# A change to a kernel

A Trainium2 kernel in raw Bass. Each change is traced through the code before it is run; then its result is given, and at the end why.

## The kernel

This version passes the check below. Parts that the changes do not touch are left out, as marked.

~~~python
import concourse.bass as bass
from concourse import mybir
from contextlib import ExitStack
F32 = mybir.dt.float32
F32R = mybir.dt.float32r
BF16 = mybir.dt.bfloat16
I32 = mybir.dt.int32
ALU = mybir.AluOpType
ACT = mybir.ActivationFunctionType
AX = mybir.AxisListType
P = 128
S = 1024
D = 512
NT = S // P
ND = D // P
BANK = 512
NHALF = S // BANK
# ... lines 18 to 21 left out
PAIRS = H // 2
# ... lines 23 to 25 left out
INNER = 1792
NI = INNER // P
RANK = 4
RIGHT = 2 * INNER + D
SIDES = RIGHT + 2 * D + INNER
HD = 16
# ... lines 32 to 34 left out
def wait(engine, semaphore, value):
    if isinstance(value, int) and value <= 0:
        return
    engine.wait_ge(semaphore, value)
class Semaphores:
    def __init__(self, nc, name):
        self.nc, self.name, self.taken = nc, name, []
# ... lines 42 to 47 left out
def norm_block(nc, name, x, hT, ident, project=None, out_dram=None, x_dram=None, scalar_work=None, vector_work=None,
               sync_work=None, projected=None, sync_first=None, sync_each=None, pool_work=None, following=None):
    with ExitStack() as ctx:
        sem = lambda n: ctx.enter_context(nc.semaphore(f"{name}_{n}"))
        sb = lambda n, s, d=F32: ctx.enter_context(nc.sbuf_tensor(f"{name}_{n}", s, d))
        var_ready, std_ready, dve_done = sem("var_ready"), sem("std_ready"), sem("dve_done")
        if project is not None:
            y_ready, y_used = projected or sem("y_ready"), sem("y_used")
# ... lines 56 to 64 left out
        py = [ctx.enter_context(nc.psum_tensor(f"{name}_py{i}", [P, D], F32)) for i in range(2)]
# ... lines 66 to 70 left out
        block = ctx.enter_context(nc.Block())
# ... lines 72 to 75 left out
            def _(sp):
                for n, (first, end) in enumerate(x_tiles):
                    sp.dma_start(x[:, first:end, :], x_dram[first * P:end * P, :].rearrange("(t p) d -> p t d", p=P)
                                 ).then_inc(x_in[n], 16)
                if following is not None:
                    following.load(sp)
# ... lines 82 to 163 left out
            def lower(t):
                dve.wait_ge(hT_hi_ready, t + 1)
                tokens = slice(t * P, (t + 1) * P)
                nc.vector.tensor_tensor(hT[1][:, :, tokens], pt[t % 2][:], hT[0][:, :, tokens].bitcast(F32), ALU.subtract
                                        ).then_inc(ht_used, 1)
# ... lines 169 to 195 left out
            def _(sp):
                if sync_work is not None:
                    sync_work(sp, 2)
                    sync_work(sp, 3)
                if sync_first is not None:
                    sync_first(sp)
                for t in range(NT):
                    if sync_work is not None and t + 4 < NT:
                        sync_work(sp, t + 4)
                    if sync_each is not None:
                        sync_each(sp, t)
                    sp.wait_ge(x_ready, t + 1)
                    sp.dma_start(out_dram[t * P:(t + 1) * P, :], x[:, t, :]).then_inc(x_out, 16)
                sp.wait_ge(x_out, 16 * NT)
        if pool_work is not None:
            @block.gpsimd
            def _(pool):
                pool_work(pool)
def front(nc, io, ident, m, x, h, pe_scratch, rows_scratch):
    sem = Semaphores(nc, "fr")
    with ExitStack() as ctx:
        sb = lambda n, s, d=F32: ctx.enter_context(nc.sbuf_tensor(f"fr_{n}", s, d))
# ... lines 218 to 223 left out
        WCUT = 8
# ... lines 225 to 248 left out
        var_ready, ln_std_ready, h_ready, ht_ready, ht_used = (sem(s) for s in (
            "var_ready", "ln_std_ready", "h_ready", "ht_ready", "ht_used"))
        eps_set, dve_done, pool_done = sem("eps_set"), sem("dve_done"), sem("pool_done")
        down_ready, ssq_ready, down_used, std_ready = sem("down_ready"), sem("ssq_ready"), sem("down_used"), sem("std_ready")
        tok_ready, turn_ready, hi_ready, parts_ready = sem("tok_ready"), sem("turn_ready"), sem("hi_ready"), sem("parts_ready")
# ... lines 254 to 256 left out
        block = ctx.enter_context(nc.Block())
        tile_of = lambda t: slice(t * P, (t + 1) * P)
        tokens_of = lambda b: slice(b * BATCH * P, (b + 1) * BATCH * P)
        half = QR - P
# ... lines 261 to 285 left out
        def _(pe):
# ... lines 287 to 299 left out
            def turn_parts(b):
                pe.wait_ge(tok_ready, b + 1)
                wait(pe, parts_ready, b)
                for n in range(BATCH):
                    t = b * BATCH + n
                    of = lambda kind: slice((2 * (kind % 2) + n) * P, (2 * (kind % 2) + n + 1) * P)
# ... lines 306 to 310 left out
            def rotary(n):
# ... lines 312 to 319 left out
                tokens, cols = tile_of(t), slice(c * BANK, (c + 1) * BANK)
# ... lines 321 to 350 left out
        def _(act):
# ... lines 352 to 372 left out
            def upper(b):
                tt = tokens_of(b)
                act.wait_ge(turn_ready, b + 1)
                if b == 0:
                    act.wait_ge(scales_in, 48)
                nc.scalar.mul(m["q1_hi"][:, tt], turn[0][:, 0:2 * P], m["qw1"][:, 0:1])
                nc.scalar.mul(m["q2"][0:half, tt], turn[0][0:half, 2 * P:4 * P], m["qw2"][:, 0:1])
                for e in range(2):
                    last = nc.scalar.mul(m["kt_hi"][e][:, tt], turn[1][:, 2 * e * P:2 * (e + 1) * P], m["kw"][:, e:e + 1])
                last.then_inc(hi_ready, 1)
            def upper_w(n):
# ... lines 384 to 386 left out
                cols = slice(n % (WCUT // 2) * cut, (n % (WCUT // 2) + 1) * cut)
# ... lines 388 to 417 left out
        def _(dve):
# ... lines 419 to 454 left out
            def lower(b):
                dve.wait_ge(hi_ready, b + 1)
                tt = tokens_of(b)
                for dst, src, scale, upper in (
                        (m["q1_lo"][:, tt], turn[0][:, 0:2 * P], m["qw1"][:, 0:1], m["q1_hi"][:, tt]),
                        (m["q2"][half:P, tt], turn[0][0:half, 2 * P:4 * P], m["qw2"][:, 0:1], m["q2"][0:half, tt]),
                        (m["kt_lo"][0][:, tt], turn[1][:, 0:2 * P], m["kw"][:, 0:1], m["kt_hi"][0][:, tt]),
                        (m["kt_lo"][1][:, tt], turn[1][:, 2 * P:4 * P], m["kw"][:, 1:2], m["kt_hi"][1][:, tt])):
                    last = nc.vector.scalar_tensor_tensor(dst, src, scale, upper.bitcast(F32), ALU.mult, ALU.subtract)
                last.then_inc(parts_ready, 1)
# ... lines 465 to 496 left out
        def _(pool):
            nc.gpsimd.memset(w_pe_lo[half:P, 1, :].bitcast(F32), 0.0).then_inc(pool_done, 1)
            pool.wait_ge(pool_done, 1)
            for n in range(WCUT):
                a, cut = n // (WCUT // 2), H * ROPE // (WCUT // 2)
                rows = slice(0, P if a == 0 else half)
                cols = slice(n % (WCUT // 2) * cut, (n % (WCUT // 2) + 1) * cut)
# ... lines 504 to 516 left out
def mla_heads(nc, io, ident, m, h, pe_scratch, r_scratch, a_scratch, finish):
    sem = Semaphores(nc, "mh")
    with ExitStack() as ctx:
        sb = lambda n, s, d=F32: ctx.enter_context(nc.sbuf_tensor(f"mh_{n}", s, d))
        first = nc.sbuf_base
        w_hi, w_lo, a_in = m["w_hi"], m["w_lo"], m["a_in"]
# ... lines 523 to 539 left out
        score_ps = [ctx.enter_context(nc.psum_tensor(f"mh_score{i}", [P, S], F32)) for i in range(2)]
        turn_ps = [ctx.enter_context(nc.psum_tensor(f"mh_turn{i}", [P, 4, P], F32)) for i in range(2)]
        mix_ps = ctx.enter_context(nc.psum_tensor("mh_mix", [P, BANK], F32))
        prep_ps = ctx.enter_context(nc.psum_tensor("mh_prep", [P, BANK], F32))
        consts, zeroed = sem("consts"), sem("zeroed")
        w_in, pe_in = sem("w_in"), sem("pe_in")
# ... lines 546 to 579 left out
        def rows_of(e):
            return slice(e * CR, (e + 1) * CR), slice((1 - e) * CR, (2 - e) * CR)
        half_of = lambda h: slice(h * BANK, (h + 1) * BANK)
        def low_probs_free(engine):
            engine.wait_ge(turns_ready, groups_before(LAST, SLOTS - 1))
        def high_free(engine):
            engine.wait_ge(mix_ready, 2 * PAIRS)
        def mixed_free(engine):
            engine.wait_ge(mix_taken, 2 * PAIRS)
# ... lines 589 to 596 stand in the diff
            def load_weights(i):
                if i:
                    sp.wait_ge(prep_ready, output_no(i - 1) + 1)
                sp.dma_start(w[:], io["w_pairs"][i * P:(i + 1) * P, :]).then_inc(w_in, 16)
            def load_rotary(i):
                wait(sp, pe_lo_ready, 4 * i)
                sp.dma_start(pe32[:], pe_scratch[i]).then_inc(pe_in, 16)
# ... lines 604 to 635 left out
            for t in range(2):
                sp.dma_start(a_in[:, t, :], a_scratch[t].rearrange("p i q -> p (i q)")).then_inc(a_loaded[t], 16)
# ... lines 638 to 641 left out
        def _(pe):
            def prep_absorb(i):
                pe.wait_ge(w_in, 16 * (i + 1))
# ... lines 645 to 664 left out
            def prep_rows(i, half):
                pe.wait_ge(prep_used, row_no(i, half))
                pe.wait_ge(inverse_ready, 2 * i + half + 1)
                nc.tensor.transpose(prep_ps[0:8, 0:P], inverse[:, half, :], ident[:]).then_inc(prep_ready, 1)
# ... lines 669 to 751 left out
        def _(act):
# ... lines 753 to 825 left out
        def _(dve):
# ... lines 827 to 839 left out
            def lower_queries(i, half):
                dve.wait_ge(q_hi_ready, 2 * i + half + 1)
                for e in range(2):
                    rows = rows_of(e)[0]
                    place = (rows, i % 2, e, half_of(half))
# ... lines 845 to 853 left out
            def take_turned(i, s):
                t, e = divmod(s, 2)
                q = slice(t % 4 * P, (t % 4 + 1) * P)
                if s >= 8:
                    dve.wait_ge(turns_ready, groups_before(i, s) + 1)
                    wait(dve, mix_ready, 2 * i)
                    nc.vector.tensor_copy(high_turned[:, 0:4, e, q], turn_ps[0][:]).then_inc(dve_turned, 1)
                elif e == 0:
                    dve.wait_ge(turns_ready, groups_before(i, s) + 1)
                    wait(dve, mix_ready, 2 * i - 1)
                    nc.vector.tensor_copy(low_turned[:, 0:t + 1, e, q], turn_ps[0][:, 0:t + 1, :]).then_inc(dve_turned, 1)
# ... lines 865 to 869 left out
            def take_mix(i, half):
# ... lines 871 to 874 left out
                nc.vector.tensor_tensor(mixed[:], mix_ps[:], spread[:], ALU.mult).then_inc(mix_taken, 1)
# ... lines 876 to 913 left out
        def _(pool):
            nc.gpsimd.memset(absorbed_lo[QR - P:P, 1, :].bitcast(F32), 0.0).then_inc(zeroed, 1)
            for i in range(PAIRS):
                pool.wait_ge(pe_hi_ready, 2 * (i + 1))
                for half in range(2):
                    for e in range(2):
                        rows = rows_of(e)[1]
                        place = (rows, i % 2, e, half_of(half))
                        nc.gpsimd.tensor_tensor(q_lo[place], pe32[rows, half_of(half)], q_hi[place].bitcast(F32), ALU.subtract
                                                ).then_inc(pe_lo_ready, 1)
            finish_gpsimd(pool)
def score_pieces(t):
    n = (t + 1) * P
    if n <= BANK:
        return [(0, n, 0)]
# ... lines 929 to 936 stand in the diff
        hT_hi, hT_lo = h
        LEFT, DOWN = 4 * RIGHT // P, 4 * (SIDES - RIGHT) // P
        KB = 1024
        x = at("x", [P, NT, D], 0)
        a_hi = [at("a_hi0", [P, PAIRS, P], 32 * KB, F32R), at("a_hi1", [P, PAIRS, P], 16 * KB, F32R)]
        a_lo = [at("a_lo0", [P, PAIRS, P], 40 * KB, F32R), at("a_lo1", [P, PAIRS, P], 24 * KB, F32R)]
        hn = at("hn", [P, 2, D], 48 * KB)
        stats, mv = at("stats", [P, 2, 6], 52 * KB), at("mv", [P, 2, 2], 52 * KB + 64)
        std, rstd, eps = at("std", [P, 2], 52 * KB + 96), at("rstd", [P, 2], 52 * KB + 128), at("eps", [P, 1], 52 * KB + 160)
        sides_f = at("sides_f", [P, LEFT + DOWN], 52 * KB + 256)
# ... lines 947 to 952 stand in the diff
        y_ready, y_used, x_ready, x_out = sem("y_ready"), sem("y_used"), sem("x_ready"), sem("x_out")
        var_ready, std_ready, dve_done = sem("var_ready"), sem("std_ready"), sem("dve_done")
        h_ready, ht_ready, hi_ready, ht_used = sem("h_ready"), sem("ht_ready"), sem("hi_ready"), sem("ht_used")
        flat = lambda part, t: part[t % 2][:].rearrange("p a n -> p (a n)")
        tile_of = lambda t: slice(t * P, (t + 1) * P)
        def sync(sp):
            def load_a(t):
                if t == NT // 2:
                    all_stored(sp)
                sp.wait_ge(a_lo_ready, t - 1)
                sp.dma_start(a_in[:, t % 2, :], a_scratch[t].rearrange("p i q -> p (i q)")).then_inc(a_loaded[t % 2], 16)
# ... lines 964 to 969 left out
            sp.wait_ge(sides_split, 2)
            for kind in range(3):
                for cols, out, parts in ((slice(0, LEFT), slice(0, RIGHT), (sides_hi, sides_hi, sides_lo)),
                                         (slice(LEFT, LEFT + DOWN), slice(RIGHT, SIDES), (sides_hi, sides_lo, sides_hi))):
                    for n, part in enumerate(parts):
                        row = 32 * kind + RANK * n
                        sp.dma_start(sides[row:row + RANK, out].bitcast(F32), part[:, cols]).then_inc(sides_out, 16)
# ... lines 977 to 990 stand in the diff
            pool.dma_start(sides_f[:, 0:LEFT], io["sides_left"]).then_inc(sides_in, 16)
            pool.dma_start(sides_f[:, LEFT:LEFT + DOWN], io["sides_right"]).then_inc(sides_in, 16)
            pool.wait_ge(sides_in, 32)
            nc.gpsimd.tensor_copy(sides_hi[:].bitcast(F32R), sides_f[:]).then_inc(sides_split, 1)
            pool.wait_ge(sides_split, 1)
            nc.gpsimd.tensor_tensor(sides_lo[:].bitcast(F32R), sides_f[:], sides_hi[:], ALU.subtract).then_inc(sides_split, 1)
        def tensor(pe):
            def project(t):
                pe.wait_ge(a_lo_ready, t + 1)
                wait(pe, y_used, t - 1)
                products = [(a, w, i) for i in range(PAIRS) for a, w in ((a_hi, w_hi), (a_hi, w_lo), (a_lo, w_hi))]
                for n, (a, w, i) in enumerate(products):
                    last = nc.tensor.matmul(py[t % 2], a[t % 2][:, i, :], w[:, i, :], start=n == 0, stop=n == len(products) - 1)
                last.then_inc(y_ready, 1)
            def transposes(t):
                pe.wait_ge(h_ready, t + 1)
                wait(pe, ht_used, t - 1)
                for k in range(ND):
                    last = nc.tensor.transpose(pt[t % 2][:, k, :], hn[:, t % 2, k * P:(k + 1) * P], ident[:])
                last.then_inc(ht_ready, 1)
            for t in range(NT):
# ... lines 1012 to 1018 stand in the diff
                wait(act, y_ready, t - 1)
                if t == 1:
                    high_free(act)
                nc.scalar.copy(flat(a_hi, t), a_in[:, t % 2, :]).then_inc(a_hi_ready, 1)
            def root(n):
                act.wait_ge(var_ready, n + 1)
                nc.scalar.activation(std[:, n % 2:n % 2 + 1], mv[:, n % 2, 1:2], ACT.Sqrt, bias=eps[:, 0:1]).then_inc(std_ready, 1)
            upper(0)
            upper(1)
            for t in range(NT):
                root(2 * t)
# ... lines 1030 to 1037 stand in the diff
            instruction.then_inc(dve_done, 1)
            dve.wait_ge(dve_done, done[0])
        def lower(dve, t):
            if t == 0:
                low_probs_free(dve)
            dve.wait_ge(a_hi_ready, t + 1)
            nc.vector.tensor_tensor(flat(a_lo, t), a_in[:, t % 2, :], flat(a_hi, t).bitcast(F32), ALU.subtract).then_inc(a_lo_ready, 1)
        def prepare_vector(dve):
            lower(dve, 0)
        def vector(dve):
# ... lines 1048 to 1053 left out
            def normed(n, out, source):
                return nc.vector.tensor_scalar(out, source, mv[:, n % 2, 0:1], rstd[:, n % 2:n % 2 + 1], ALU.subtract, ALU.mult)
            def lower_h(t):
                dve.wait_ge(hi_ready, t + 1)
                nc.vector.tensor_tensor(hT_lo[:, :, tile_of(t)], pt[t % 2][:], hT_hi[:, :, tile_of(t)].bitcast(F32), ALU.subtract
                                        ).then_inc(ht_used, 1)
            nc.vector.memset(eps[:], LN_EPS)
            lower(dve, 1)
# ... lines 1062 to 1067 stand in the diff
                dve.wait_ge(y_used, t + 1)
                nc.vector.tensor_tensor(x[:, t, :], x[:, t, :], yn[:], ALU.add).then_inc(x_ready, 1)
                dve.wait_ge(x_ready, t + 1)
                moments(2 * t + 1, x[:, t, :])
                reciprocal(2 * t + 1)
                wait(dve, ht_ready, t - 1)
# ... lines 1074 to 1179 stand in the diff
    def __init__(self, nc, ctx, stage, io, h, at, free):
        sem = lambda s: ctx.enter_context(nc.semaphore(f"ai_{s}"))
        sb = lambda n, s, dt=F32: ctx.enter_context(nc.sbuf_tensor(f"ai_{n}", s, dt))
        block = lambda n, dt, number: at(f"ai_{n}", [P, ND, D], dt, "d", number * ND * D)
        self.nc, self.io, self.h, self.free = nc, io, h, free
        self.w = [block(f"w{c}", F32, c) for c in range(3)]
        self.w_hi = [block(f"w_hi{c}", F32R, n) for c, n in enumerate((3, 4, 0))]
        self.w_lo = [block(f"w_lo{c}", F32R, n) for c, n in enumerate((5, 6, 1))]
        self.full = at("ai_full", [P, 4, BANK], F32, "full", 0)
        self.ring = at("ai_ring", [P, 4, 2, BANK], F32R, "down_lo", 2 * S)
        self.bias = sb("bias", [P, 4 * ND])
        self.banks = [stage.enter_context(nc.psum_tensor(f"ah_score{i}", [P, 2, BANK], F32)) for i in range(2)]
        self.w_in, self.bias_in = [sem(f"w_in{c}") for c in range(3)], sem("bias_in")
        self.w_hi_ready, self.w_ready, self.ready, self.hi_ready, self.first_lo_ready, self.full_ready, self.lo_ready, self.v_ready = (
            sem(s) for s in ("w_hi_ready", "w_ready", "ready", "hi_ready", "first_lo_ready", "full_ready", "lo_ready", "v_ready"))
        self.part_out = [sem(f"part_out{i}") for i in range(4)]
        self.NQK = 2 * ND * NHALF
        self.COUNT = self.NQK + NT
    def place(self, n):
        blk, r = divmod(n, 4)
        half, kind = r // 2, 1 - r % 2
# ... lines 1201 to 1203 left out
    def piece(self, i):
        if i < 2 * ND:
            c, cols = 1 - i % 2, slice(i // 2 * P, (i // 2 + 1) * P)
            return tuple(m[c][:, :, cols] for m in (self.w, self.w_hi, self.w_lo))
        return tuple(m[2][:, i - 2 * ND, :] for m in (self.w, self.w_hi, self.w_lo))
    def load(self, sp):
        w = self.io["qkv_w"]
        self.free(sp)
        for c in (1, 0):
            sp.dma_start(self.w[c][:, :, 0:P], w[:, :, c * D:c * D + P]).then_inc(self.w_in[0], 16)
        for c in (1, 0):
            sp.dma_start(self.w[c][:, :, P:D], w[:, :, c * D + P:(c + 1) * D]).then_inc(self.w_in[1], 16)
        sp.dma_start(self.bias[:, 0:3 * ND], self.io["bias_qkv"]).then_inc(self.bias_in, 16)
        sp.dma_start(self.w[2][:], w[:, :, 2 * D:3 * D]).then_inc(self.w_in[2], 16)
    def upper(self, act, i):
        raw, hi, _ = self.piece(i)
        if i == 0:
            act.wait_ge(self.w_in[0], 32)
        if i == 2:
            act.wait_ge(self.w_in[1], 32)
        if i == 2 * ND:
            act.wait_ge(self.w_in[2], 16)
            act.wait_ge(self.w_ready, 2 * ND)
        self.nc.scalar.copy(hi, raw).then_inc(self.w_hi_ready, 1)
    def lower(self, engine, i):
        raw, hi, lo = self.piece(i)
        engine.wait_ge(self.w_hi_ready, i + 1)
        (self.nc.vector if i < 2 else self.nc.gpsimd).tensor_tensor(lo, raw, hi.bitcast(F32), ALU.subtract).then_inc(self.w_ready, 1)
    def product(self, pe, n, steps):
# ... lines 1233 to 1246 left out
        if steps[-1] == ND - 1:
            last.then_inc(self.ready, 1)
    def take_upper(self, act, n):
        kind, blk, _ = self.place(n)
        if n == 0:
            act.wait_ge(self.bias_in, 16)
        act.wait_ge(self.ready, n + 1)
# ... lines 1254 to 1262 left out
    def take_first_lower(self, dve, n):
        kind, blk, _ = self.place(n)
# ... lines 1265 to 1274 left out
    def store(self, sp, n, qk):
        kind, blk, half = self.place(n)
        first = (kind * ND + blk) * P
        for part in range(2):
# ... lines 1279 to 1286 left out
class Shares:
    def __init__(self, nc, layer, scratch, parts, bias, at, place):
        sem = lambda n: layer.enter_context(nc.semaphore(f"as_{n}"))
        sb = lambda n, s, d=F32: layer.enter_context(nc.sbuf_tensor(f"as_{n}", s, d))
        self.nc, self.inverse_rows = nc, scratch["inverse_mha"]
        self.hi, self.lo, self.bias = *parts, bias
        self.c, self.spread = (at(f"as_{n}", [P, S], F32, place, i * S) for i, n in enumerate(("c", "spread")))
        self.sums = [sb(f"sums{i}", [P, 16]) for i in range(NHALF)]
        self.inverse = [sb(f"inverse{i}", [P, 16]) for i in range(NHALF)]
        self.sums_in, self.inverse_out = ([sem(f"{n}{i}") for i in range(NHALF)] for n in ("sums_in", "inverse_out"))
        self.c_in, self.spread_in = ([[sem(f"{n}_{r}{i}") for i in range(NHALF)] for r in range(2)] for n in ("c_in", "spread_in"))
        self.inverse_ready, self.multiplied, self.hi_ready, self.ready = (
            sem(n) for n in ("inverse_ready", "multiplied", "hi_ready", "ready"))
    def place(self, g, half):
        return slice(64 * (g % 2), 64 * (g % 2) + 64), slice(half * BANK, (half + 1) * BANK)
    def put(self, sp, g, half, out, out_taken):
        rows, cols = self.place(g, half)
# ... lines 1304 to 1307 left out
        for n in range(4):
            first = rows.start + n * HD
# ... lines 1310 to 1314 left out
        g, half = divmod(b, NHALF)
# ... lines 1316 to 1318 left out
    def spread_inverse(self, sp, g, half):
        rows, cols = self.place(g, half)
# ... lines 1321 to 1326 left out
    def divide(self, pool, g, half):
        rows, cols = self.place(g, half)
# ... lines 1329 to 1342 left out
def mha_tail(nc, ctx, ident, x, later, shares, out_dram, at, banks, started):
    sem = lambda n: ctx.enter_context(nc.semaphore(f"at_{n}"))
    sb = lambda n, s, d=F32: ctx.enter_context(nc.sbuf_tensor(f"at_{n}", s, d))
# ... lines 1346 to 1349 left out
    hT_hi, hT_lo = (at(f"at_{n}", [P, 2, ND, P], F32R, "down_hi", 2 * D * i) for i, n in ((3, "hT_hi"), (4, "hT_lo")))
    py, pz, pt = banks
    eps_set, dve_done = sem("eps_set"), sem("dve_done")
    y_ready, z_ready, t_ready, y_used, z_used, t_used = (sem(n) for n in (
# ... lines 1354 to 1356 left out
    var_ready, std_ready, scale_ready = ([sem(f"{n}{i}") for i in range(3)] for n in ("var_ready", "std_ready", "scale_ready"))
    tokens = lambda t: slice(t * P, (t + 1) * P)
# ... lines 1359 to 1484 left out
def mha_heads(nc, io, scratch, later, shares, products, place, finish):
    with ExitStack() as ctx:
        sem = lambda s: ctx.enter_context(nc.semaphore(f"ah_{s}"))
        sb = lambda n, s, dt=F32: ctx.enter_context(nc.sbuf_tensor(f"ah_{n}", s, dt))
# ... lines 1489 to 1500 left out
        out, probs, raw, codes, zeros, scales = (place[n] for n in ("out", "probs", "raw", "codes", "zeros", "scales"))
# ... lines 1502 to 1505 left out
        ring = ctx.enter_context(nc.psum_tensor("ah_ring", [P, 3, BANK], F32))
        score_ps = products.banks
        mix_ps = ctx.enter_context(nc.psum_tensor("ah_mix", [P, BANK], F32))
# ... lines 1509 to 1516 left out
        banks = ([ring[:, n, :] for n in range(2)], [score_ps[0][:, n, :] for n in range(2)],
# ... lines 1518 to 1523 left out
        block = ctx.enter_context(nc.Block())
# ... lines 1525 to 1543 left out
        def _(sp):
# ... lines 1545 to 1551 left out
            def put_max(g, half):
                sp.wait_ge(rows_ready, NHALF * g + half + 1)
                for c in range(2):
                    to = q_stack[g % DEPTH][PARTS:P:64, c, half * BANK:(half + 1) * BANK].bitcast(F32)
                    by_quarter = to.rearrange("p (t k q) -> p t k q", t=4, k=4)
                    for k in range(4):
                        first = 32 * k + 8 * c
# ... lines 1559 to 1615 left out
        def _(pool):
# ... lines 1617 to 1655 left out
        def _(pe):
# ... lines 1657 to 1712 left out
        def _(act):
# ... lines 1714 to 1722 left out
            for n in range(products.NQK):
# ... lines 1724 to 1726 left out
                if n == 3:
                    for i in range(4):
                        act.wait_ge(products.part_out[i], 32)
                    load_stacks(act, 0, (1,))
            for t in range(NT):
                act.wait_ge(products.ready, products.NQK + t + 1)
                nc.scalar.copy(v[t][:].rearrange("p (h r) -> p h r", h=H)[:, :, 0:HD],
                               products.bank(products.NQK + t).rearrange("p (h r) -> p h r", h=H)).then_inc(products.v_ready, 1)
# ... lines 1735 to 1745 left out
        def _(dve):
# ... lines 1747 to 1749 left out
            def join(b):
                half = b % NHALF
                if b < NHALF:
                    dve.wait_ge(cleared, NHALF)
                dve.wait_ge(max_taken, HALF_MAX * (b + 1))
                wait(dve, rows_ready, b - 1)
                halves = minus_half[:, HALF_MAX * b:HALF_MAX * (b + 1)].rearrange("q (t c two p) -> q t c p two", c=2, two=2, p=2)
                nc.vector.tensor_reduce(minus_max[half][:, 0:16].rearrange("q (c p t) -> q t c p", p=2, c=2), halves, AX.X, ALU.min).then_inc(max_joined, 1)
            def turn(b):
                half = b % NHALF
                dve.wait_ge(max_joined, b + 1)
                wait(dve, rows_in[half], 16 * 8 * (b // NHALF))
# ... lines 1762 to 1788 left out
def two_layers(nc, io, out_dram):
    with ExitStack() as ctx:
        sb = lambda n, s, dt=F32: ctx.enter_context(nc.sbuf_tensor(n, s, dt))
        dram = lambda n, shape: nc.dram_tensor(f"{n}_scratch", shape, F32, kind="Internal").ap()
        ident, x = sb("ident", [P, P]), sb("x", [P, NT, D])
        x_dram_out = dram("x", (S, D))
        scratch = {"qk": dram("qk", (2, 2 * D, S)), "rows_01": dram("rows_01", (2, 4 * S)),
                   "inverse_mha": dram("inverse_mha", (GROUPS, NHALF, P, 16)),
                   "pe": dram("pe", (PAIRS, P, S)), "inverse": dram("inverse", (PAIRS, 2, 8, P)),
                   "a": dram("a", (NT, P, PAIRS, P))}
        flat_x = x[:].rearrange("p t n -> p (t n)")
        with ExitStack() as first:
            sb = lambda n, s, dt=F32: first.enter_context(nc.sbuf_tensor(n, s, dt))
            h = (sb("h_hi", [P, ND, S], F32R), sb("h_lo", [P, ND, S], F32R))
            offsets = {"shared": nc.sbuf_base}
# ... lines 1804 to 1809 stand in the diff
                m = {"q1_hi": ranks[0], "q1_lo": ranks[1], "q2": ranks[2], "kt_hi": ranks[3:5], "kt_lo": ranks[5:7],
                     "ck": sb("ck", [P, NT, 3 * CR]), "qw1": sb("qw1", [P, 1]), "qw2": sb("qw2", [QR - P, 1]),
                     "kw": sb("kw", [P, 2]), "kw2": sb("kw2", [P, 1]), "mask": sb("mask", [P, P])}
                front(nc, io, ident, m, x, h, scratch["pe"], scratch["rows_01"])
                m["w_hi"], m["w_lo"] = sb("w_vo_hi", [P, PAIRS, D], F32R), sb("w_vo_lo", [P, PAIRS, D], F32R)
# ... lines 1815 to 1821 stand in the diff
                offsets["d"] = nc.sbuf_base
                d = sb("d", [P, NI, S])
                offsets["down_hi"] = nc.sbuf_base
# ... lines 1825 to 1831 stand in the diff
                def scalar_work(act, t):
                    wait(act, used, t - 1)
                    nc.scalar.copy(d_hi[:, t % 2, :, :], d[:, :, t * P:(t + 1) * P]).then_inc(d_hi_ready, 1)
                def vector_work(dve, t):
                    dve.wait_ge(d_hi_ready, t + 1)
                    nc.vector.tensor_tensor(d_lo[:, t % 2, :, :], d[:, :, t * P:(t + 1) * P],
                                            d_hi[:, t % 2, :, :].bitcast(F32), ALU.subtract).then_inc(d_lo_ready, 1)
                def project(pe, t, out):
                    pe.wait_ge(d_lo_ready, t + 1)
                    products = [(a, w, i) for i in range(NI) for a, w in ((d_hi, down_hi), (d_hi, down_lo), (d_lo, down_hi))]
# ... lines 1842 to 1844 left out
                def at(name, shape, dtype, place, first):
                    return nc.alloc_sbuf_tensor_at(name, shape, dtype, offset=offsets[place] + 4 * first)
# ... lines 1847 to 1852 left out
                products = Products(nc, layer, stage, io, h, at, d_free)
                norm_block(nc, "n2", x, h, ident, x_dram=x_dram_out, project=project, scalar_work=scalar_work,
                           vector_work=vector_work, projected=used, following=products)
                split = lambda name, n: at(f"later_{name}", [P, ND, D], F32R, "d", (3 + n) * ND * D)
# ... lines 1857 to 1861 left out
                place = {"q_stack": [stack("q_stack0", "down_hi", 0), stack("q_stack1", "down_hi", 2), stack("q_stack2", "down_lo", 1)],
# ... lines 1863 to 1870 left out
                def finish(ctx, banks, started):
                    return mha_tail(nc, ctx, ident, x, later, shares, out_dram, at, banks, started)
                mha_heads(nc, io, scratch, later, shares, products, place, finish)
def layouts(i):
# ... lines 1875 to 1893 left out
    inner = lambda k: a[k].T.reshape(ND, P, NI, P).transpose(2, 1, 0, 3).reshape(NI, P, D)
# ... lines 1895 to 1917 left out
def kernel(**inputs):
# ... lines 1919 to 1923 left out
    io = {k[3:]: nc.dram_tensor(k, v.shape, mybir.dt.from_np(v.dtype), kind="ExternalInput").ap() for k, v in arrays.items()}
# ... lines 1925 to 1928 left out
~~~

## The check

Each version is built for the chip and then run in the instruction-level simulator with its race detector on. The run must end, and the outputs must be finite and agree with the reference within bounds. A version can fail by a data race, a semaphore race, a deadlock, NaN or inf, wrong values, a read of memory that it has not written, or a refusal by the build. The simulator fills memory that was never written with NaN and refuses most reads of bytes that still belong to an earlier tile. The race detector takes semaphore waits and drains, with what follows from them, as order. Queue order serves between TensorE's matmuls and transposes, except in the row-tile case below; on another engine it does not order a compute instruction's write after an earlier compute instruction's read, whatever the distance. It also counts as data races, when nothing orders them, two engines on one PSUM bank and 32-partition quadrant, reads included; two matmuls from different row tiles of one tiling mode into one bank and quadrant; and two Pool instructions in which different Q7 cores both read or both write the same 16 partitions, the cores being counted from each operand's start partition. A wait on an engine's compute instruction covers its earlier compute instructions. Most reads of SBUF or PSUM bytes last written under another tensor's name are refused, padding included.

## Change 1, to the kernel above

~~~diff
--- before.py
+++ after.py
@@ -589,8 +589,10 @@
         def all_stored(engine):
             engine.wait_ge(mixed_out, 16 * 2 * PAIRS)
         banks = ([ps[:, 0:BANK] for ps in score_ps], turn_ps)
+        inner_banks = ([score_ps[1][:, BANK:S], mix_ps[:], prep_ps[:]], [score_ps[0][:, BANK:S], score_ps[1][:, 0:BANK]],
+                       [score_ps[0][:, 0:BANK], turn_ps[0][:].rearrange("p k n -> p (k n)")])
         finish_sync, finish_gpsimd, finish_tensor, finish_scalar, finish_vector, prepare_vector = finish(
-            ctx, first, banks, low_probs_free, high_free, mixed_free, all_stored)
+            ctx, first, banks, inner_banks, low_probs_free, high_free, mixed_free, all_stored)
         block = ctx.enter_context(nc.Block())
         @block.sync
         def _(sp):
@@ -929,8 +931,8 @@
     if n == BANK + P:
         return [(0, BANK - P, P), (BANK - P, n, P)]
     return [(0, BANK, 0), (BANK, n, 0)]
-def mla_output(nc, io, ident, m, h, sides, w_in, work, a_scratch, x_dram_out):
-    def finish(ctx, first, banks, low_probs_free, high_free, mixed_free, all_stored):
+def mla_output(nc, io, ident, m, h, sides, inner, low, a_scratch, x_dram_out):
+    def finish(ctx, first, banks, inner_banks, low_probs_free, high_free, mixed_free, all_stored):
         sem = lambda n: ctx.enter_context(nc.semaphore(f"mo_{n}"))
         at = lambda n, s, place, d=F32: nc.alloc_sbuf_tensor_at(f"mo_{n}", s, d, offset=first + place)
         w_hi, w_lo, a_in, a_loaded = m["w_hi"], m["w_lo"], m["a_in"], m["a_loaded"]
@@ -947,6 +949,7 @@
         sides_hi, sides_lo = (at(n, [P, LEFT + DOWN], place) for n, place in (("sides_hi", 55520), ("sides_lo", 56384)))
         yn = at("yn", [P, D], 59616)
         py, pt = banks
+        inner.begin(ctx, *inner_banks, [(first - low) // 4 + place * KB // 4 for place in (40, 32)])
         x_in = [sem(f"x_in{n}") for n in range(2)]
         sides_in, sides_split, sides_out = m["sides_in"], sem("sides_split"), sem("sides_out")
         a_hi_ready, a_lo_ready = sem("a_hi_ready"), sem("a_lo_ready")
@@ -977,14 +980,12 @@
             for t in range(NT):
                 if t + 4 < NT:
                     load_a(t + 4)
-                if t >= NT - 2:
-                    it = t - (NT - 2)
-                    sp.wait_ge(a_lo_ready, t + 1)
-                    sp.dma_start(ffn_weights(work)[:, it, :], io["w_inner"][it * P:(it + 1) * P, :]).then_inc(w_in[it], 16)
-                if t == NT - 1:
-                    sp.wait_ge(sides_out, 3 * 96)
+                if t >= NT - 4 and t < NT - 2:
+                    sp.wait_ge(a_lo_ready, t + 3)
+                    inner.load(sp, t - (NT - 4))
                 sp.wait_ge(x_ready, t + 1)
                 sp.dma_start(x_dram_out[tile_of(t), :], x[:, t, :]).then_inc(x_out, 16)
+            inner.rest_sync(sp)
             sp.wait_ge(x_out, 16 * NT)
         def gpsimd(pool):
             mixed_free(pool)
@@ -1012,7 +1013,23 @@
                 project(t)
                 if t:
                     transposes(t - 1)
+                if t == NT - 3:
+                    pe.wait_ge(sides_out, 3 * 96)
+                    inner.scales(pe, 0)
+                if t == NT - 2:
+                    inner.scales(pe, 1)
+            pe.wait_ge(y_used, NT - 1)
+            inner.products(pe, 0, range(2))
+            pe.wait_ge(y_used, NT)
+            inner.products(pe, 1, (0,))
             transposes(NT - 1)
+            pe.wait_ge(ht_used, NT - 1)
+            inner.products(pe, 1, (1,))
+            pe.wait_ge(ht_used, NT)
+            inner.products(pe, 2, range(2))
+            inner.scales(pe, 2)
+            inner.products(pe, 3, range(2))
+            inner.rest_tensor(pe)
         def scalar(act):
             def upper(t):
                 act.wait_ge(a_loaded[t % 2], 16 * (t // 2 + 1))
@@ -1030,8 +1047,22 @@
                 root(2 * t + 1)
                 if t + 2 < NT:
                     upper(t + 2)
+                if t == NT - 2:
+                    act.wait_ge(y_ready, NT - 1)
+                    inner.upper(act, 0)
+                    inner.upper(act, 1)
+                if t == NT - 1:
+                    inner.gate(act, 0)
                 act.wait_ge(ht_ready, t + 1)
                 nc.scalar.copy(hT_hi[:, :, tile_of(t)], pt[t % 2][:]).then_inc(hi_ready, 1)
+            inner.upper_down(act, 0)
+            inner.upper_down(act, 1)
+            inner.gate(act, 1)
+            inner.gate(act, 2)
+            inner.upper(act, 2)
+            inner.upper_down(act, 2)
+            inner.gate(act, 3)
+            inner.rest_scalar(act)
         done = [0]
         def then(dve, instruction):
             done[0] += 1
@@ -1062,6 +1093,8 @@
             for t in range(NT):
                 dve.wait_ge(y_ready, t + 1)
                 moments(2 * t, py[t % 2])
+                if t == NT - 1:
+                    lower_h(t - 1)
                 dve.wait_ge(x_in[min(t, 1)], 16)
                 reciprocal(2 * t)
                 normed(2 * t, yn[:], py[t % 2]).then_inc(y_used, 1)
@@ -1074,106 +1107,143 @@
                 normed(2 * t + 1, hn[:, t % 2, :], x[:, t, :]).then_inc(h_ready, 1)
                 if t + 2 < NT:
                     lower(dve, t + 2)
-                if t:
+                if 0 < t < NT - 1:
                     lower_h(t - 1)
+                if t == NT - 3:
+                    inner.scale(dve, 0)
+                if t == NT - 2:
+                    inner.scale(dve, 1)
+                    inner.lower(dve, 0)
+                    inner.lower(dve, 1)
+            inner.join(dve, 0)
             lower_h(NT - 1)
+            dve.wait_ge(x_out, 16 * NT)
+            inner.lower_down(dve, 0)
+            inner.lower_down(dve, 1)
+            inner.join(dve, 1)
+            inner.scale(dve, 2)
+            inner.join(dve, 2)
+            inner.lower(dve, 2)
+            inner.lower_down(dve, 2)
+            inner.join(dve, 3)
+            inner.rest_vector(dve)
         return sync, gpsimd, tensor, scalar, vector, prepare_vector
     return finish
-def ffn_inner(nc, io, h, sides, w_in, work, d, down_hi, down_lo):
-    with ExitStack() as ctx:
-        sem = lambda s: ctx.enter_context(nc.semaphore(f"ff_{s}"))
-        sb = lambda n, s, dt=F32: ctx.enter_context(nc.sbuf_tensor(f"ff_{n}", s, dt))
-        hT_hi, hT_lo = h
-        w, gated = ffn_weights(work), work[:, 6 * D:].rearrange("p (a n) -> p a n", a=2)
-        w_hi, w_lo = sb("w_hi", [P, 2, 2 * D], F32R), sb("w_lo", [P, 2, 2 * D], F32R)
+class FeedForward:
+    def __init__(self, nc, io, h, sides, w_in, work, low):
+        at = lambda n, s, place, dt=F32: nc.alloc_sbuf_tensor_at(f"ff_{n}", s, dt, offset=low + 4 * place)
+        self.nc, self.io, self.h, self.w_in, self.at = nc, io, h, w_in, at
+        self.w, self.gated = ffn_weights(work), work[:, 6 * D:].rearrange("p (a n) -> p a n", a=2)
+        self.d = at("d", [P, NI, S], 0)
+        self.down_hi, self.down_lo = at("down_hi", [P, NI, D], NI * S, F32R), at("down_lo", [P, NI, D], NI * (S + D), F32R)
         rows_of = [slice(32 * kind, 32 * kind + 3 * RANK) for kind in range(3)]
-        su = [sides[rows_of[n], n * INNER:(n + 1) * INNER] for n in range(2)]
-        su_down = sides[rows_of[2], 2 * INNER:RIGHT]
-        sv = [sides[rows_of[n], RIGHT + n * D:RIGHT + (n + 1) * D] for n in range(2)]
-        sv_down = sides[rows_of[2], RIGHT + 2 * D:SIDES]
-        scale_ps = ctx.enter_context(nc.psum_tensor("ff_scale", [P, 3 * D], F32))
-        gate_ps = [ctx.enter_context(nc.psum_tensor(f"ff_gate{i}", [P, BANK], F32)) for i in range(2)]
-        up_ps = [ctx.enter_context(nc.psum_tensor(f"ff_up{i}", [P, BANK], F32)) for i in range(2)]
-        scale_ready, scaled, hi_ready, split = (sem(s) for s in ("scale_ready", "scaled", "hi_ready", "split"))
-        gate_ready, up_ready, gated_ready, d_ready = sem("gate_ready"), sem("up_ready"), sem("gated_ready"), sem("d_ready")
-        block = ctx.enter_context(nc.Block())
-        half_of = lambda h: slice(h * BANK, (h + 1) * BANK)
-        @block.sync
-        def _(sp):
-            for it in range(2, NI):
-                sp.wait_ge(split, it - 1)
-                sp.dma_start(w[:, it % 2, :], io["w_inner"][it * P:(it + 1) * P, :]).then_inc(w_in[it % 2], 16)
-        @block.tensor
-        def _(pe):
-            def scales(it):
-                wait(pe, scaled, it)
-                of = slice(it * P, (it + 1) * P)
-                for k in range(ND):
-                    for n in range(2):
-                        last = nc.tensor.matmul(scale_ps[:, n * D + k * P:n * D + (k + 1) * P], sv[n][:, k * P:(k + 1) * P],
-                                                su[n][:, of], start=True, stop=True)
-                    if k == 0:
-                        nc.tensor.matmul(scale_ps[:, 2 * D:3 * D], sv_down[:, of], su_down, start=True, stop=True
-                                         ).then_inc(scale_ready, 1)
-                last.then_inc(scale_ready, 1)
-            def products(it):
-                pe.wait_ge(split, it + 1)
-                for half in range(NHALF):
-                    wait(pe, d_ready, 2 * it + half - 1)
-                    for n, (out, ready) in enumerate(((gate_ps, gate_ready), (up_ps, up_ready))):
-                        for k in range(ND):
-                            cols = slice(n * D + k * P, n * D + (k + 1) * P)
-                            for m, (weights, h) in enumerate(((w_hi, hT_hi), (w_hi, hT_lo), (w_lo, hT_hi))):
-                                final = nc.tensor.matmul(out[half][:], weights[:, it % 2, cols], h[:, k, half_of(half)],
-                                                         start=k == 0 and m == 0, stop=k == ND - 1 and m == 2)
-                        final.then_inc(ready, 1)
-            scales(0)
-            for it in range(NI):
-                if it + 1 < NI:
-                    scales(it + 1)
-                products(it)
-        @block.scalar
-        def _(act):
-            def upper(it):
-                act.wait_ge(scaled, it + 1)
-                wait(act, up_ready, 2 * it - 2)
-                nc.scalar.copy(w_hi[:, it % 2, :], w[:, it % 2, 0:2 * D])
-                nc.scalar.copy(down_hi[:, it, :], w[:, it % 2, 2 * D:3 * D]).then_inc(hi_ready, 1)
-            def gate(it, half):
-                act.wait_ge(gate_ready, 2 * it + half + 1)
-                wait(act, d_ready, 2 * it + half - 1)
-                nc.scalar.activation(gated[:, half, :], gate_ps[half][:], ACT.Silu).then_inc(gated_ready, 1)
-            upper(0)
-            for it in range(NI):
-                gate(it, 0)
-                if it + 1 < NI:
-                    upper(it + 1)
-                gate(it, 1)
-        @block.vector
-        def _(dve):
-            def scale(it):
-                dve.wait_ge(w_in[it % 2], 16 * (it // 2 + 1))
-                dve.wait_ge(scale_ready, 2 * (it + 1))
-                nc.vector.tensor_tensor(w[:, it % 2, :], w[:, it % 2, :], scale_ps[:], ALU.mult).then_inc(scaled, 1)
-            def lower(it):
-                dve.wait_ge(hi_ready, it + 1)
-                wait(dve, up_ready, 2 * it - 2)
-                nc.vector.tensor_tensor(w_lo[:, it % 2, :], w[:, it % 2, 0:2 * D], w_hi[:, it % 2, :].bitcast(F32), ALU.subtract)
-                nc.vector.tensor_tensor(down_lo[:, it, :], w[:, it % 2, 2 * D:3 * D], down_hi[:, it, :].bitcast(F32), ALU.subtract
-                                        ).then_inc(split, 1)
-            def join(it, half):
-                dve.wait_ge(gated_ready, 2 * it + half + 1)
-                dve.wait_ge(up_ready, 2 * it + half + 1)
-                nc.vector.tensor_tensor(d[:, it, half_of(half)], gated[:, half, :], up_ps[half][:], ALU.mult).then_inc(d_ready, 1)
-            scale(0)
-            lower(0)
-            for it in range(NI):
-                if it + 1 < NI:
-                    scale(it + 1)
-                join(it, 0)
-                if it + 1 < NI:
-                    lower(it + 1)
-                join(it, 1)
+        self.su = [sides[rows_of[n], n * INNER:(n + 1) * INNER] for n in range(2)]
+        self.su_down = sides[rows_of[2], 2 * INNER:RIGHT]
+        self.sv = [sides[rows_of[n], RIGHT + n * D:RIGHT + (n + 1) * D] for n in range(2)]
+        self.sv_down = sides[rows_of[2], RIGHT + 2 * D:SIDES]
+        self.jobs = [(0, 0), (1, 0), (0, 1), (1, 1)] + [(it, half) for it in range(2, NI) for half in range(NHALF)]
+    def begin(self, ctx, scale_ps, gate_ps, up_ps, early):
+        sem = lambda s: ctx.enter_context(self.nc.semaphore(f"ff_{s}"))
+        end = NI * (S + 2 * D)
+        self.scale_ps, self.gate_ps, self.up_ps = scale_ps, gate_ps, up_ps
+        self.w_hi = [self.at(f"w_hi{n}", [P, 2 * D], place, F32R) for n, place in enumerate((early[0], early[1], end, end + 2 * D))]
+        self.w_lo = [self.at(f"w_lo{n}", [P, 2 * D], place, F32R) for n, place in
+                     enumerate((early[0] + 2 * D, early[1] + 2 * D, end + 4 * D, end + 6 * D))]
+        self.scale_ready, self.scaled, self.hi_ready, self.split = sem("scale_ready"), sem("scaled"), sem("hi_ready"), sem("split")
+        self.gate_ready, self.up_ready, self.gated_ready, self.d_ready = (
+            sem("gate_ready"), sem("up_ready"), sem("gated_ready"), sem("d_ready"))
+        self.down_hi_ready, self.down_ready = sem("down_hi_ready"), sem("down_ready")
+    def slot(self, it):
+        return it if it < 2 else 2 + it % 2
+    def load(self, sp, it):
+        if it >= 2:
+            sp.wait_ge(self.down_ready, it - 1)
+        sp.dma_start(self.w[:, it % 2, :], self.io["w_inner"][it * P:(it + 1) * P, :]).then_inc(self.w_in[it % 2], 16)
+    def scales(self, pe, it):
+        wait(pe, self.scaled, it)
+        of = slice(it * P, (it + 1) * P)
+        for k in range(ND):
+            for n in range(2):
+                last = self.nc.tensor.matmul(self.scale_ps[n][:, k * P:(k + 1) * P], self.sv[n][:, k * P:(k + 1) * P],
+                                             self.su[n][:, of], start=True, stop=True)
+            if k == 0:
+                self.nc.tensor.matmul(self.scale_ps[2][:, 0:D], self.sv_down[:, of], self.su_down, start=True, stop=True
+                                      ).then_inc(self.scale_ready, 1)
+        last.then_inc(self.scale_ready, 1)
+    def products(self, pe, j, kinds):
+        it, half = self.jobs[j]
+        tokens = slice(half * BANK, (half + 1) * BANK)
+        if 0 in kinds:
+            pe.wait_ge(self.split, it + 1)
+            wait(pe, self.d_ready, j - 1)
+        for n in kinds:
+            out, ready = ((self.gate_ps, self.gate_ready), (self.up_ps, self.up_ready))[n]
+            for k in range(ND):
+                cols = slice(n * D + k * P, n * D + (k + 1) * P)
+                for m, (weights, h) in enumerate(((self.w_hi, self.h[0]), (self.w_hi, self.h[1]), (self.w_lo, self.h[0]))):
+                    final = self.nc.tensor.matmul(out[j % 2], weights[self.slot(it)][:, cols], h[:, k, tokens],
+                                                  start=k == 0 and m == 0, stop=k == ND - 1 and m == 2)
+            final.then_inc(ready, 1)
+    def free(self, engine, it):
+        if it >= 2:
+            engine.wait_ge(self.up_ready, 3 if it == 2 else 2 * it - 2)
+    def scale(self, dve, it):
+        dve.wait_ge(self.w_in[it % 2], 16 * (it // 2 + 1))
+        dve.wait_ge(self.scale_ready, 2 * (it + 1))
+        for n in range(3):
+            part = self.w[:, it % 2, n * D:(n + 1) * D]
+            last = self.nc.vector.tensor_tensor(part, part, self.scale_ps[n], ALU.mult)
+        last.then_inc(self.scaled, 1)
+    def upper(self, act, it):
+        act.wait_ge(self.scaled, it + 1)
+        self.free(act, it)
+        self.nc.scalar.copy(self.w_hi[self.slot(it)][:], self.w[:, it % 2, 0:2 * D]).then_inc(self.hi_ready, 1)
+    def upper_down(self, act, it):
+        self.nc.scalar.copy(self.down_hi[:, it, :], self.w[:, it % 2, 2 * D:3 * D]).then_inc(self.down_hi_ready, 1)
+    def lower(self, dve, it):
+        dve.wait_ge(self.hi_ready, it + 1)
+        self.free(dve, it)
+        self.nc.vector.tensor_tensor(self.w_lo[self.slot(it)][:], self.w[:, it % 2, 0:2 * D],
+                                     self.w_hi[self.slot(it)][:].bitcast(F32), ALU.subtract).then_inc(self.split, 1)
+    def lower_down(self, dve, it):
+        dve.wait_ge(self.down_hi_ready, it + 1)
+        self.nc.vector.tensor_tensor(self.down_lo[:, it, :], self.w[:, it % 2, 2 * D:3 * D], self.down_hi[:, it, :].bitcast(F32),
+                                     ALU.subtract).then_inc(self.down_ready, 1)
+    def gate(self, act, j):
+        act.wait_ge(self.gate_ready, j + 1)
+        wait(act, self.d_ready, j - 1)
+        self.nc.scalar.activation(self.gated[:, j % 2, :], self.gate_ps[j % 2], ACT.Silu).then_inc(self.gated_ready, 1)
+    def join(self, dve, j):
+        it, half = self.jobs[j]
+        dve.wait_ge(self.gated_ready, j + 1)
+        dve.wait_ge(self.up_ready, j + 1)
+        self.nc.vector.tensor_tensor(self.d[:, it, half * BANK:(half + 1) * BANK], self.gated[:, j % 2, :], self.up_ps[j % 2], ALU.mult
+                                     ).then_inc(self.d_ready, 1)
+    def rest_sync(self, sp):
+        for it in range(2, NI):
+            self.load(sp, it)
+    def rest_tensor(self, pe):
+        for it in range(2, NI):
+            if it + 1 < NI:
+                self.scales(pe, it + 1)
+            for half in range(NHALF):
+                self.products(pe, 2 * it + half, range(2))
+    def rest_scalar(self, act):
+        for it in range(2, NI):
+            self.gate(act, 2 * it)
+            if it + 1 < NI:
+                self.upper(act, it + 1)
+                self.upper_down(act, it + 1)
+            self.gate(act, 2 * it + 1)
+    def rest_vector(self, dve):
+        for it in range(2, NI):
+            if it + 1 < NI:
+                self.scale(dve, it + 1)
+            self.join(dve, 2 * it)
+            if it + 1 < NI:
+                self.lower(dve, it + 1)
+                self.lower_down(dve, it + 1)
+            self.join(dve, 2 * it + 1)
 def ffn_weights(work):
     return work[:, 0:6 * D].rearrange("p (a n) -> p a n", a=2)
 class Products:
@@ -1804,6 +1874,7 @@
             shared = sb("shared", [P, 7 * S], F32R)
             w_in = [first.enter_context(nc.semaphore(f"ff_w_in{i}")) for i in range(2)]
             sides = shared[0:64 + 3 * RANK, 0:SIDES]
+            low = nc.sbuf_base
             with ExitStack() as layer:
                 sb = lambda n, s, dt=F32: layer.enter_context(nc.sbuf_tensor(n, s, dt))
                 ranks = [shared[:, n * S:(n + 1) * S] for n in range(7)]
@@ -1815,7 +1886,8 @@
                 m["a_in"] = flat_x.rearrange("p (a n) -> p a n", a=2)
                 m["a_loaded"] = [layer.enter_context(nc.semaphore(f"a_loaded{n}")) for n in range(2)]
                 m["sides_in"] = layer.enter_context(nc.semaphore("sides_in"))
-                finish = mla_output(nc, io, ident, m, h, sides, w_in, flat_x, scratch["a"], x_dram_out)
+                inner = FeedForward(nc, io, h, sides, w_in, flat_x, low)
+                finish = mla_output(nc, io, ident, m, h, sides, inner, low, scratch["a"], x_dram_out)
                 mla_heads(nc, io, ident, m, h, scratch["pe"], scratch["inverse"], scratch["a"], finish)
             with ExitStack() as layer:
                 sb = lambda n, s, dt=F32: layer.enter_context(nc.sbuf_tensor(n, s, dt))
@@ -1825,7 +1897,6 @@
                 down_hi = sb("down_hi", [P, NI, D], F32R)
                 offsets["down_lo"] = nc.sbuf_base
                 down_lo = sb("down_lo", [P, NI, D], F32R)
-                ffn_inner(nc, io, h, sides, w_in, flat_x, d, down_hi, down_lo)
                 d_hi, d_lo = (shared[:, n * 2 * NI * P:(n + 1) * 2 * NI * P].rearrange("p (a k n) -> p a k n", a=2, k=NI)
                               for n in range(2))
                 d_hi_ready, d_lo_ready, used = (layer.enter_context(nc.semaphore(f"fp_{n}")) for n in ("d_hi", "d_lo", "used"))
~~~

### Trace

1. Hunks in order.
- `mla_heads`: adds `inner_banks`. Scale goes to `score_ps[1][:, BANK:S]`, `mix_ps`, `prep_ps`. Gate goes to `score_ps[0][:, BANK:S]`, `score_ps[1][:, 0:BANK]`. Up goes to `score_ps[0][:, 0:BANK]`, `turn_ps[0]`.
- `mla_output`: takes `inner`, `low`.
- `inner.begin`: ten `ff_` semaphores; early weight slots at `first`+40 KiB and +32 KiB.
- sync: weight loads move to t=4,5; the `sides_out` wait leaves SP; `rest_sync` is added.
- tensor, scalar, vector: feed-forward steps are interleaved; `lower_h(6)` moves up; DVE waits on `x_out`.
- `ffn_inner` becomes `FeedForward`, with `ff_d`, `ff_down_hi`, `ff_down_lo`, `ff_w_hi0..3`, `ff_w_lo0..3` placed from `low`.
- `two_layers`: adds `low` and `inner`; the `ffn_inner(...)` call is deleted, while `d`, `down_hi`, `down_lo` stay as `sb(...)` tensors.

2. Do the earlier weight loads overwrite live `a_in`? `a_in` is `flat_x` in two slots, columns 0–2047 and 2048–4095. `w` takes 0–1535 and 1536–3071; `gated` takes 3072–4095.
- t=4: `a_lo_ready >= 7` means `lower(dve, 6)` has finished, and it had waited for `a_hi_ready` 7. Slot 0 is free.
- t=5: `a_lo_ready >= 8` frees slot 1.
- `gate(act, 0)` waits `gate_ready` 1, which follows `split` 1, a DVE instruction after `lower(dve, 7)`. That covers the `gated` write.

3. Removed waits. SP's `sides_out` wait reappears as `pe.wait_ge(sides_out, 3 * 96)`; 3·2·3 = 18 DMAs × 16 = 288 matches. The old block boundary also goes. `mix_ps` is covered by `mixed_free(pool)` → `sides_split` → `sides_out`. The last readers of `prep_ps` and the upper half of `score_ps[1]` are in lines left out.

4. Is there a wait cycle at the seam?
- PE t=5 runs `scales(0)`, giving `scale_ready` 2. DVE t=5 runs `scale(0)` with `w_in[0]` 16, giving `scaled` 1.
- PE t=6 runs `scales(1)`, giving 4. DVE t=6 runs `scale(1)`, giving `scaled` 2.
- ACT t=6 runs `upper(0)`, `upper(1)`; DVE `lower(0)`, `lower(1)` give `split` 2.
- PE t=7: `transposes(6)` needs `h_ready` 7 and `ht_used` 5. Tile 4's `lower_h` in DVE trip 5 gives 5; trip 6 gives `h_ready` 7.
- DVE t=7: `lower_h(6)` needs `mo_hi_ready` 7, from ACT's t=6 copy, which needs `ht_ready` 7 from that transpose.
- Job 0 gives `gate_ready` 1 and `up_ready` 1. ACT t=7 runs `gate(0)`, then waits `ht_ready` 8. PE reaches `transposes(7)` after `y_used` 8 and job 1's gate, whose `d_ready` wait is 0.
- `join(0)`, `lower_h(7)` give `d_ready` 1 and `ht_used` 8, so job 2 starts. `x_out` 128 depends on eight stores, all issued before `rest_sync`.
- `load(2)` needs `down_ready` 1, then `scale(2)` needs `w_in[0]` 32 and `scale_ready` 6. Job 3 needs `d_ready` 2 from `join(1)`, which comes before `scale(2)`.
- Middle, it=7: jobs 14 and 15 need `split` 8 and `d_ready` 13, 14; `load(8)` needs `down_ready` 7. Last, it=13: job 27 needs `d_ready` 26 from `join(25)`.

Every wait has its producer earlier in the chain.

5. Do two engines meet on a PSUM bank? The Trainium skill, "PSUM — Partial Sum Buffer", says any two engines on one bank and quadrant collide, reads included.
- Job 0's up output is `py[0]`, freed by `pe.wait_ge(y_used, NT - 1)`.
- Job 1's gate output is `py[1]`, freed by `y_used` 8.
- Job 1's up output is `pt[0]`, freed by `ht_used` 7, which follows ACT's copy through `hi_ready`.
- From job 2 on, `d_ready >= j - 1` covers both readers of job j−2.
- `gate(act, 0)` reads the upper bank of `score_ps[0]`, while the up matmuls write its lower bank.
- The three scale row tiles (partitions 0, 32, 64) each have their own bank, and `scaled >= it` guards the rewrite.

Each output is 512 fp32, one bank, and each DVE op has one PSUM input, so the operands are legal.

6. SBUF overlays, in KiB from `low`: `ff_d` 0–56, `ff_down_hi` 56–84, `ff_down_lo` 84–112, late `w_hi` 112–120, late `w_lo` 120–128. The 8 KiB spacing of `a_hi`/`a_lo` gives PAIRS = 16, so `w_vo_hi` and `w_vo_lo` are 32 KiB each. `CR` is left out; with CR = 64, `ck` is 6 KiB and `first` lies near 70.7.
- Early slots cover `a_lo0` and `a_hi0`, last read by `project(6)`; `act.wait_ge(y_ready, NT - 1)` closes that.
- `down_hi[0:2]` at 56–60 covers `w_vo_lo`; ACT has waited `ht_ready` 8, a PE instruction after `project(7)`.
- `down_lo[0:2]` at 84–88 covers the end of `mo_x`; `dve.wait_ge(x_out, 16 * NT)` stands before it.
- `w_hi2` at 112–116 covers early slot 0 (110.7–118.7); `free` waits `up_ready` 3, the end of job 2, the last use of it=0.
- `w_hi3` waits `up_ready` 4. `w_lo2` and `w_lo3` cover `hn`, the statistics and `sides_*`, all read before PE's job 2.

On that value of `CR` no overlay is unordered.

7. Space in bytes. Below `low`: `ident` 512 + `x` 16384 + `h` 32768 + `shared` 28672 = 78336. The new top is 4·(14·2048 + 8·512) = 131072. The sum is 209408, against about 212,800, leaving about 3,400 above the `ff_` tensors. The number of semaphores live in `mla_heads` cannot be formed from the printed lines.

8. Reads inside the class. `ff_w_hi` is written by `upper` before `lower` and `products`; `ff_w_lo` by `lower` before `split`; `ff_down_hi` by `upper_down` before `lower_down`. `upper_down` has no wait of its own, but follows `upper`'s `scaled >= it + 1`. Job 0 reads tokens 0–511 after `ht_used` 5; jobs 2 and 3 read 512–1023 after `ht_used` 8. These all read under the name that wrote.

9. Who writes `d`, under that name, before its first read? The second layer still has `d = sb("d", [P, NI, S])`, with `down_hi` and `down_lo` after it, at the same addresses as the `ff_` tensors. Their writers were `join`, `upper` and `lower` of `ffn_inner`, which received them as arguments; that call is deleted. The new writer is `self.d = at("d", ...)`, and `at` names it `f"ff_{n}"`, so `ff_d`. No line rebinds `d` to `inner.d`. In `norm_block(nc, "n2", ...)`, `scalar_work` at t=0 executes `nc.scalar.copy(d_hi[:, t % 2, :, :], d[:, :, t * P:(t + 1) * P])`. Those bytes were last written as `ff_d`. The check refuses most reads of bytes last written under another tensor's name. `vector_work` reads `d` again, and `project` reads `down_hi` and `down_lo` in the same state.

10. Weighing. Steps 2–6 and 8 close on printed waits, apart from the readers noted in step 3 and the value of `CR`. Step 7 fits. A race or a build refusal in omitted lines remains possible only. The fault in step 9 is certain on every schedule once the run reaches block `n2`. The forecast is a refused read at the first copy out of `d`.

Verdict before the run: it reads memory that it has not written, or goes out of bounds (chance of passing: 6 in 100).

### Result

The version read memory that it had not written, or went out of bounds.

~~~text
RuntimeError: Attempt to read data for sbuf tensor d (id: 82) accessed memory that's potentially conflicting with
  - ff_d_1236 (line 1134, 
~~~

## Trying a fix

Step 9 found this fault: tensor `d` (id 82) is the `sb` name being read, and `ff_d_1236`, from the `at` lambda on line 1134, the name that wrote. The message is cut there. The same rebinding must cover `down_hi` and `down_lo`; the `sb` calls stay as reservations.

~~~diff
--- before.py
+++ after.py
@@ -1898,4 +1898,5 @@
                 offsets["down_lo"] = nc.sbuf_base
                 down_lo = sb("down_lo", [P, NI, D], F32R)
+                d, down_hi, down_lo = inner.d, inner.down_hi, inner.down_lo
                 d_hi, d_lo = (shared[:, n * 2 * NI * P:(n + 1) * 2 * NI * P].rearrange("p (a k n) -> p a k n", a=2, k=NI)
                               for n in range(2))
~~~

`scalar_work`, `vector_work` and `project` now read through `inner.d`, `inner.down_hi` and `inner.down_lo`, the names that `join`, `upper_down` and `lower_down` wrote. Shapes, dtypes and addresses are unchanged, and no space or semaphore is added; the `sb` calls still hold `offsets` and the base for later tensors. The remaining risk is a race in the new overlays or in left-out readers that the refused read hid. The printed waits order the overlays, so a pass is likely. Chance of passing: 85 in 100.

The patched version passed the check.

The run confirms that reading through `inner` ends the refusal and that no further fault shows in the simulator; the patched version was not run on a chip. If `nc.sbuf_base` is back at `low`, which the forecast's "addresses are unchanged" takes for granted, the same instructions touch the same bytes, so the patch only quiets the check by mending the names. It adds no wait and gives up no overlap. The `down_hi` and `down_lo` rebindings were not tested alone.

## Why change 1 failed

The rule is the check's own, as stated with it: most reads of SBUF or PSUM bytes last written under another tensor's name are refused. Before the change, `ffn_inner(nc, io, h, sides, w_in, flat_x, d, down_hi, down_lo)` received the second layer's tensors and wrote under the names that `norm_block` later read.

Only the checker objects: `low = nc.sbuf_base` precedes the first layer's allocations, the second layer likely starts there again, and the offsets 0, `NI * S` and `NI * (S + D)` match. The reads would then get the right bytes.

The trace in hindsight. Step 9 decided it, and its second finding, on `down_hi` and `down_lo`, is met in the patched version by the same added line.

Step 3 rested on left-out readers of `prep_ps` and `score_ps[1]`, step 6 on a guessed CR = 64 and an inferred PAIRS = 16, step 7 on an unformed semaphore count. The failing run built, and the patched version, which differs in one line that rebinds three names, passed, so these doubts are settled for the simulator; the value of `CR` stays unprinted.

To carry over. When a producer moves into an earlier block and its outputs are placed with `alloc_sbuf_tensor_at` under new names, follow every later reader and check that it is bound to the tensor that was written, not to a fresh `sb(...)` over the same bytes.
